# A change to a kernel

A Trainium2 kernel in raw Bass. Each change is traced through the code before it is run; then its result is given, and at the end why.

## The inputs

From the reference program:

~~~python
kernel_name = 'mk_early_fusion_d1_tok_img512_r4_da2184'
~~~

The reference program's inputs, by name, type and shape:

~~~text
x: float32 [16, 3, 224, 224]
txt: float32 [16, 128, 128]
L0_tok_W: float32 [128, 2352]
L0_tok_b: float32 [128]
L0_tok_class_token: float32 [1, 128]
L0_tok_pos_embed: float32 [65, 128]
L0_attn_Wqk: float32 [128, 256]
L0_attn_bqk: float32 [256]
L0_attn_lepe_w: float32 [128, 1, 3]
L0_attn_lepe_b: float32 [128]
L0_ffn_gate_w: float32 [8, 128]
L0_ffn_biases: float32 [8]
L0_ffn_w1: float32 [8, 128, 256]
L0_ffn_w3: float32 [8, 128, 256]
L0_ffn_w2: float32 [8, 256, 128]
L0_ffn_sw1: float32 [128, 256]
L0_ffn_sw3: float32 [128, 256]
L0_ffn_sw2: float32 [256, 128]
~~~

## The kernel

This version passes the check below. Parts that the changes do not touch are left out, as marked.

~~~python
import numpy as np
import concourse.bass as bass
from concourse import mybir
from contextlib import ExitStack
F32 = mybir.dt.float32
F32R = mybir.dt.float32r
BF16 = mybir.dt.bfloat16
I32 = mybir.dt.int32
U32 = mybir.dt.uint32
ALU = mybir.AluOpType
ACT = mybir.ActivationFunctionType
AX = mybir.AxisListType
P = 128
B, CH, IMG, GRID = 16, 3, 224, 8
PATCH = IMG // GRID
IN_D = CH * PATCH * PATCH
KB = IN_D // P
KR = IN_D - KB * P
D = 128
NP_, NT = GRID * GRID, 128
SEQ = 1 + NP_ + NT
NTOK = B * SEQ
H, HD = 8, 16
G = B // 2
LN_EPS, Z_EPS = 1e-5, 1e-6
E, HID = 8, 256
J = 3 * G + 1
CLS = J - 1
NID = J * P
CAP = 3328
TILES = (2 * NTOK - E) // P + E
ROW = D + 1
BIG = 1 << 20
U = 8
SLOTS = 2
FIRST = [(0, 4), (4, 9), (9, 14), (14, KB)]
FIRST_AT = {a: i for i, (a, _) in enumerate(FIRST)}
assert TILES % U == 0 and U % SLOTS == 0 and CAP >= NTOK + P and CAP % 256 == 0
C_ID, C_TRI, C_MASK = 0, P, 2 * P
C_COS = 3 * P
C_SIN = C_COS + 2 * HD
C_CHOICE = C_SIN + 2 * HD
C_RANK = C_CHOICE + E
C_BASE = C_RANK + E
C_ONES = C_BASE + E
C_IOTA = C_ONES + E
C_HALF = C_IOTA + TILES
C_SPLIT = C_HALF + 6
C_VALID = C_SPLIT + 4
C_BUF = C_VALID + 1
NCONST = C_BUF + U
# ... lines 52 to 80 left out
def build(nc, patches, txt, w_tok, cls, pos, wqk, bqk, small, gate_b,
          w1, w3, w2, sw1, sw3, sw2, consts, dests, out):
    xs_dram = nc.dram_tensor("xs_dram", [E * CAP + P, ROW], F32).ap()
    y_dram = nc.dram_tensor("y_dram", [2 * NID, D], F32).ap()
    ctx = ExitStack()
    with ctx:
        def sb(name, shape, dt=F32):
            return ctx.enter_context(nc.sbuf_tensor(name, shape, dt))
        def pb(name):
            return ctx.enter_context(nc.psum_tensor(name, [P, 512], F32))
        def sem(name):
            return ctx.enter_context(nc.semaphore(name))
        def sems(name, n):
            return [sem(f"{name}{i}") for i in range(n)]
# ... lines 95 to 131 left out
        att = sb("att", [P, 5, 3, 2 * D])
# ... lines 133 to 150 left out
        GATE_AT, PLACE_AT, TOTAL_AT = 400, 440, 480
# ... lines 152 to 198 left out
        YC = 6
        CHUNKS = [(a, min(a + YC, J)) for a in range(0, J, YC)]
        first_loaded = sems("first_loaded", len(FIRST))
        s_cst, s_wtok, s_cls, s_pos, s_wqk, s_bq, s_cols, s_ids, s_wexp = (
            sem(n) for n in ("s_cst", "s_wtok", "s_cls", "s_pos", "s_wqk", "s_bq", "s_cols", "s_ids", "s_wexp"))
        x_loaded, txt_loaded = sems("x_loaded", 2), sems("txt_loaded", 3)
        ones_set, turns_set, pad_set, ids_ready = sem("ones_set"), sem("turns_set"), sem("pad_set"), sem("ids_ready")
# ... lines 206 to 208 left out
        C_STAT, C_NM, C_FT, C_KVC = 1, 2, 3, 4
        C_LV, C_RS, C_ROW, C_COL, C_EX, C_SET = 1, 2, 3, 6, 7, 10
        C_ROWT, C_QK, C_QKT, C_KV = 1, 2, 3, 4
# ... lines 212 to 217 left out
        qka_done, qkb_done, exa_done, exb_done, fta_done, ftb_done = (
            sem(n) for n in ("qka_done", "qkb_done", "exa_done", "exb_done", "fta_done", "ftb_done"))
        cs_done, rr_done, ks_done = sem("cs_done"), sem("rr_done"), sem("ks_done")
        qT_done, qrT_done, qc_done, qrc_done = sem("qT_done"), sem("qrT_done"), sem("qc_done"), sem("qrc_done")
        kv_done, kst_done, kvt_done, kvm_done, ksm_done = (
# ... lines 223 to 226 left out
        sr_done, h2_done = sem("sr_done"), sem("h2_done")
# ... lines 228 to 248 left out
        def tiles_of(g):
            return list(range(3 * g, 3 * g + 3)) + ([CLS] if g == G - 1 else [])
        def rows_of(j):
            return B if j == CLS else P
# ... lines 253 to 260 left out
        SH = G + 1
# ... lines 262 to 264 left out
        EARLY = 6
# ... lines 266 to 287 left out
        def _(sp):
# ... lines 289 to 298 left out
            for g in range(1, G):
# ... lines 300 to 308 left out
                if g == 2:
                    sp.dma_start(sw13[:, 0:HID], sw1[:, :]).then_inc(s_wexp, 16)
                    sp.dma_start(sw13[:, HID:2 * HID], sw3[:, :]).then_inc(s_wexp, 16)
                    sp.dma_start(sw2_sb[:], sw2.rearrange("(k q) d -> q k d", q=P)).then_inc(s_wexp, 16)
                    sp.dma_start(w13[:, :, 0:HID], w1.rearrange("e d h -> d e h")).then_inc(s_wexp, 16)
                    sp.dma_start(w13[:, :, HID:2 * HID], w3.rearrange("e d h -> d e h")).then_inc(s_wexp, 16)
                    sp.dma_start(w2_sb[:], w2.rearrange("e (k q) d -> q e k d", q=P)).then_inc(s_wexp, 16)
            def loaded_values(name, ap, n, low, high):
                regs = [sp.alloc_register(f"{name}{i}") for i in range(n)]
# ... lines 318 to 359 left out
        def _(act):
            A = nc.scalar.activation
# ... lines 362 to 372 left out
            def inverse_log(g):
                act.wait_ge(den_done, g + 1)
                A(zl[:], bank[0 if g == G - 1 else 5][:, 0:2 * SEQ], ACT.Ln, bias=Z_EPS).then_inc(zl_done, 1)
            def inverse(g):
                act.wait_ge(zl_done, g + 1)
                after(act, ot_done, g)
                A(zr[:], zl[:], ACT.Exp, scale=-1.0).then_inc(zr_done, 1)
            def columns2(g):
                act.wait_ge(x2_turned, g + 1)
                nc.scalar.copy(x2T[:, 3 * P * g:3 * P * g + 3 * P], bank[6][:, 0:3 * P]).then_inc(x2T_done, 1)
            def columns1(g):
                act.wait_ge(xt_turned, g + 1)
                after(act, hl_done, g - 1)
                nc.scalar.copy(xT[g % 2][:, 2:2 * SEQ], bank[2][:, 0:2 * (SEQ - 1)]).then_inc(xT_done, 1)
            def scores(g):
                act.wait_ge(gate_done, g + 1)
                nc.scalar.copy(sc[:, 3 * g:3 * g + 3, :], bank[6][:, GATE_AT:GATE_AT + 3 * E].rearrange(
                    "p (j e) -> p j e", e=E)).then_inc(sc_done, 1)
            def exps_most(g):
                act.wait_ge(qka_done, g + 1)
                after(act, ftb_done, g)
                A(ex[:, 0:2, :], bank[0][:].rearrange("p (t c) -> p t c", t=2), ACT.Exp, bias=-1.0).then_inc(exa_done, 1)
            def exps_rest(g):
                act.wait_ge(qkb_done, g + 1)
                A(ex[:, 2, :], bank[1][:, 0:2 * D], ACT.Exp, bias=-1.0).then_inc(exb_done, 1)
            def centre_tap(g):
                act.wait_ge(xT_done, g + 1)
                after(act, s_done, g - 1)
                A(hl[g % 2][:], xT[g % 2][:], ACT.Identity, bias=cols[:, 3:4], scale=cols[:, 1:2]).then_inc(lc_done, 1)
            def queries(g):
                act.wait_ge(qT_done, g + 1)
                after(act, num_done, g)
                nc.scalar.copy(qq[:, 0, 1:SEQ, :].rearrange("p t b -> p (t b)"), bank[2][:, 0:2 * (SEQ - 1)]).then_inc(qc_done, 1)
            def turned_queries(g):
                act.wait_ge(qrT_done, g + 1)
                after(act, num_done, g)
                nc.scalar.copy(qq[:, 1, 1:SEQ, :].rearrange("p t b -> p (t b)"), bank[3][:, 0:2 * (SEQ - 1)]).then_inc(qrc_done, 1)
# ... lines 410 to 415 left out
            def rstd_texts(turn, first, end):
# ... lines 417 to 419 left out
                A(texts_of(rs1, first, end), texts_of(lv1, first, end), ACT.Exp, scale=-0.5).then_inc(rsx_done, 1)
            def rstd2(g):
                act.wait_ge(st2_done, g + 1)
                at = slice(3 * g, 3 * g + 3)
                A(lv2[:, at], mv2[:, at, 1], ACT.Ln, bias=LN_EPS).then_inc(lv2_done, 1)
                act.wait_ge(lv2_done, g + 1)
                A(rs2[:, at], lv2[:, at], ACT.Exp, scale=-0.5).then_inc(rs2_done, 1)
            def key_sums(g):
                act.wait_ge(kst_done, g + 1)
                for b in range(2):
                    last = A(ksm[:, b, :], mask, ACT.Copy, scale=kst[:, b:b + 1])
                last.then_inc(ksm_done, 1)
# ... lines 432 to 443 left out
            def by_turns(g):
                act.wait_ge(xrow_done, g + 1)
                after(act, kv_done, g - 1)
                for b in range(2):
                    last = A(xm[g % 2][:, b, :], xrow[g % 2][:, 0, :], ACT.Copy, scale=cst[:, C_HALF + b:C_HALF + b + 1])
                last.then_inc(xm_done, 1)
            def norm2(g):
                act.wait_ge(nm2_done, g + 1)
                for j in range(3 * g, 3 * g + 3):
                    last = A(xd[:, j, :, 0:D], hrow[:, j, :].rearrange("p (o d) -> p o d", o=1).broadcast_to([P, 2, D]),
                             ACT.Identity, bias=nm2[:, j:j + 1], scale=rs2[:, j:j + 1])
                last.then_inc(x2_done, 1)
# ... lines 456 to 461 left out
            act.wait_ge(cls_pe, C_ROWT)
            nc.scalar.copy(xclsT[:], bank[6][:, 0:B]).then_inc(cls_act, 1)
            for i in range(2):
                nc.scalar.copy(xT[i][:, 0:2], bank[6][:, 0:2]).then_inc(cls_act, 1)
            act.wait_ge(cls_pe, C_QK)
            A(ex_c[:], bank[1][0:B, 0:2 * D], ACT.Exp, bias=-1.0).then_inc(cls_act, 1)
            act.wait_ge(s_cols, 32)
            def round_w13(e):
                part = slice(e * 2 * HID, (e + 1) * 2 * HID)
                nc.scalar.copy(w13_h[:, part], w13_flat[:, part]).then_inc(wh_done, 1)
            for i in range(-1, G - 1):
                if i == 0:
                    act.wait_ge(cls_pe, C_QKT)
                    for k in range(2):
                        nc.scalar.copy(qq[:, k, 0, :], bank[6][:, 32:34]).then_inc(cls_act, 1)
                    nc.scalar.copy(kc[:], bank[6][:, 64:65]).then_inc(cls_act, 1)
                if i >= 1:
                    inverse(i - 1)
                if i >= 0:
                    exps_most(i)
                    by_turns(i)
                    exps_rest(i)
                    centre_tap(i)
                if i >= 1:
                    rstd2(i - 1)
                if i + 1 < G:
                    if i < 2:
                        rstd_texts(i + 2, i + 1, G if i == 1 else i + 2)
                    norm_texts(i + 1)
                if i >= 1:
                    norm2(i - 1)
                if i >= 0:
                    queries(i)
                if i >= 1:
                    columns2(i - 1)
                if i + 1 < G:
                    rstd1(i + 1)
                    norm_patches(i + 1)
                if i >= 0:
                    key_sums(i)
                if i >= 1:
                    scores(i - 1)
                if i >= 0:
                    turned_queries(i)
                if i + 1 < G:
                    columns1(i + 1)
                if i >= 0:
                    inverse_log(i)
            def shared_silu(c, m):
                n = shared_cols(c)[1]
                act.wait_ge(sh_up, 2 * c + m + 1)
                after(act, sh_mul, 2 * c - 1 + m)
                A(sh_s[m][:, 0:n], bank[up_banks(c, m)[0]][:, 0:n], ACT.Silu).then_inc(sh_act, 1)
            act.wait_ge(s_wexp, 96)
            act.wait_ge(tok_done, G)
            inverse(G - 2)
            exps_most(G - 1)
            exps_rest(G - 1)
            round_w13(0)
            centre_tap(G - 1)
            by_turns(G - 1)
            queries(G - 1)
            round_w13(1)
            round_w13(2)
            round_w13(3)
            key_sums(G - 1)
            rstd2(G - 2)
            turned_queries(G - 1)
            inverse_log(G - 1)
            inverse(G - 1)
            act.preload_act_table(ACT.Silu)
            norm2(G - 2)
            shared_silu(0, 0)
            act.wait_ge(s_done, G)
            nc.scalar.copy(s_col[:].rearrange("p (g b) -> p g b", b=2), s_all[:, :, 0:2]).then_inc(s_done, 1)
            columns2(G - 2)
            shared_silu(0, 1)
            act.preload_act_table_set("natural_log_exp_and_others")
            scores(G - 2)
            act.wait_ge(st2_done, G + 1)
            last_tiles = [(P, slice(3 * (G - 1), CLS)), (B, slice(CLS, J))]
            for rows, at in last_tiles:
                last = A(lv2[0:rows, at], mv2[0:rows, at, 1], ACT.Ln, bias=LN_EPS)
            last.then_inc(lv2_done, 1)
            act.wait_ge(lv2_done, G)
            for rows, at in last_tiles:
                last = A(rs2[0:rows, at], lv2[0:rows, at], ACT.Exp, scale=-0.5)
            last.then_inc(rs2_done, 1)
            act.preload_act_table(ACT.Silu)
            shared_silu(1, 0)
            shared_silu(1, 1)
            act.wait_ge(nm2_done, G)
            A(xd[:, CLS - 1, 0, 0:D], hrow[:, CLS - 1, :], ACT.Identity, bias=nm2[:, CLS - 1:CLS],
              scale=rs2[:, CLS - 1:CLS]).then_inc(x2_done, 1)
            shared_silu(2, 0)
            act.wait_ge(x2_turned, G)
            nc.scalar.copy(x2T[:, 3 * P * (G - 1):3 * P * (G - 1) + 3 * P + B], bank[6][:, 0:3 * P + B]).then_inc(x2T_done, 1)
            shared_silu(2, 1)
            act.wait_ge(gate_done, G)
            nc.scalar.copy(sc[:, 3 * (G - 1):CLS, :], bank[6][:, GATE_AT:GATE_AT + 3 * E].rearrange("p (j e) -> p j e", e=E))
            nc.scalar.copy(sc[0:B, CLS, :], bank[6][0:B, GATE_AT + 3 * E:GATE_AT + 4 * E]).then_inc(sc_done, 1)
            act.wait_ge(x2_done, G + 1)
            for j in tiles_of(G - 1):
                rows = rows_of(j)
                nc.scalar.copy(xd[0:rows, j, 1, 0:D], xd[0:rows, j, 0, 0:D]).then_inc(twice_done, 1)
            shared_silu(3, 0)
            round_w13(4)
            shared_silu(3, 1)
            round_w13(5)
            shared_silu(4, 0)
            round_w13(6)
            shared_silu(4, 1)
            shared_silu(5, 0)
            round_w13(7)
            shared_silu(5, 1)
            act.wait_ge(top_done, 1)
            A(sg[:], by_slot[:], ACT.Exp, scale=-1.0).then_inc(sg_done, 1)
            act.preload_act_table(ACT.Silu)
            def gate(n, u):
                at, q = slot(u, 0), u % 2
                act.wait_ge(up_done[at], turns(n, u, 0))
                after(act, hm_done[slot(u, 2)], turns(n, u, 2))
                A(hs[q][:], bank[2 + q][:, 0:HID], ACT.Silu).then_inc(silu_done[at], 1)
            def turned(n, u):
                at, q = slot(u, 1), (u - 1) % 2
                act.wait_ge(th_done[at], turns(n, u, 1))
                after(act, dn_done[slot(u, 3)], turns(n, u, 3))
                nc.scalar.copy(hmT[q][:], bank[4 + q][:, 0:HID].rearrange("p (m t) -> p m t", m=2)).then_inc(hmT_done[at], 1)
            def result(n, u):
                at, q, buf = slot(u, 2), u % 2, (u - 2) % U
                act.wait_ge(dn_done[at], turns(n, u, 2))
                after(act, y_sent[buf], 16 * (n - 1 if u < 2 else n))
                nc.scalar.copy(ys[buf][:], bank[6 + q][:, 0:D]).then_inc(ys_done[at], 1)
            def act_step(n, u):
                if exists(n, u, 0):
                    gate(n, u)
                if exists(n, u, 1):
                    turned(n, u)
                if exists(n, u, 2):
                    result(n, u)
            expert_steps(act, act_step, 2)
            def second_results(c):
                a = CHUNKS[c][0]
                act.wait_ge(y_loaded[1][c], 16)
                for j in range(a, weighed_by_act(c)):
                    last = A(y_rows[:, 1, j, :], y_rows[:, 1, j, :], ACT.Copy, scale=weight[:, 1, j:j + 1])
                last.then_inc(scaled, 1)
            act.wait_ge(weight_done, 1)
            shared_silu(EARLY, 0)
            shared_silu(EARLY, 1)
            shared_silu(EARLY + 1, 0)
            second_results(0)
            shared_silu(EARLY + 1, 1)
            shared_silu(EARLY + 2, 0)
            shared_silu(EARLY + 2, 1)
            for c in range(1, len(CHUNKS) - 1):
                second_results(c)
            for c in range(2, len(CHUNKS)):
                act.wait_ge(fin_done, c + 1)
                for dst, src in out_views(c)[1::2]:
# ... lines 622 to 663 left out
        def _(dve):
            V = nc.vector
            steps = [0]
            def then(ins):
                steps[0] += 1
                ins.then_inc(chain, 1)
                dve.wait_ge(chain, steps[0])
# ... lines 671 to 679 left out
            def less_mean(nm, mv, rs, rows, at):
                return V.scalar_tensor_tensor(out=nm[0:rows, at], in0=mv[0:rows, at, 0], scalar=-1.0, in1=rs[0:rows, at],
                                              op0=ALU.mult, op1=ALU.mult)
# ... lines 683 to 698 left out
            def mean2(g):
                dve.wait_ge(rs2_done, g + 1)
                less_mean(nm2, mv2, rs2, P, slice(3 * g, 3 * g + 3)).then_inc(nm2_done, 1)
            def elu_most(g):
                dve.wait_ge(exa_done, g + 1)
                after(dve, ks_done, g)
                V.scalar_tensor_tensor(out=ft[:, 0:2, :], in0=ex[:, 0:2, :], scalar=1.0,
                                       in1=bank[0][:].rearrange("p (t c) -> p t c", t=2),
                                       op0=ALU.min, op1=ALU.max).then_inc(fta_done, 1)
# ... lines 708 to 718 left out
            def turn(g):
                dve.wait_ge(cs_done, g + 1)
                after(dve, kv_done, g)
                after(dve, qrT_done, g)
                V.tensor_tensor(rr[:], cc[:], ss[:], ALU.add).then_inc(rr_done, 1)
            def heads(g):
                dve.wait_ge(kv_done, g + 1)
                after(dve, num_done, g)
                after(dve, ksm_done, g)
                V.tensor_tensor(kst[:], bank[4][:, 2 * D:2 * D + 2], kc[:].broadcast_to([P, 2]), ALU.add).then_inc(kst_done, 1)
                V.tensor_tensor(kvt[:], bank[4][:, 0:2 * D].rearrange("p (b c) -> p b c", b=2),
                                mask.rearrange("p (o c) -> p o c", o=1).broadcast_to([P, 2, D]), ALU.mult).then_inc(kvt_done, 1)
                dve.wait_ge(kvt_done, g + 1)
                V.tensor_tensor(kvm[:], kvt[:], kv_c[:].rearrange("p (o c) -> p o c", o=1).broadcast_to([P, 2, D]),
                                ALU.add).then_inc(kvm_done, 1)
            def tap_before(g):
                x, y, n = xT[g % 2], hl[g % 2], 2 * (SEQ - 1)
                dve.wait_ge(lc_done, g + 1)
                V.scalar_tensor_tensor(out=y[:, 2:2 + n], in0=x[:, 0:n], scalar=cols[:, 0:1], in1=y[:, 2:2 + n],
                                       op0=ALU.mult, op1=ALU.add).then_inc(tap_done, 1)
            def tap_behind(g):
                x, y, n = xT[g % 2], hl[g % 2], 2 * (SEQ - 1)
                dve.wait_ge(tap_done, g + 1)
                V.scalar_tensor_tensor(out=y[:, 0:n], in0=x[:, 2:2 + n], scalar=cols[:, 2:3], in1=y[:, 0:n],
                                       op0=ALU.mult, op1=ALU.add).then_inc(hl_done, 1)
            def attended(g):
                dve.wait_ge(zr_done, g + 1)
                dve.wait_ge(num_done, g + 1)
                V.tensor_tensor(ot[:], bank[4][:, 0:2 * SEQ], zr[:], ALU.mult).then_inc(ot_done, 1)
            def mixed(g):
                dve.wait_ge(ot_done, g + 1)
                dve.wait_ge(hl_done, g + 1)
                V.tensor_tensor(s_all[:, g, :], ot[:], hl[g % 2][:], ALU.add).then_inc(s_done, 1)
            def second_rows(g):
                dve.wait_ge(sr_done, g + 1)
                at = slice(3 * g, 3 * g + 3)
                V.tensor_tensor(hrow[:, at, :], bank[3][:, 0:3 * D].rearrange("p (t d) -> p t d", t=3), hrow[:, at, :],
                                ALU.add).then_inc(h2_done, 1)
            def second_stats(g):
                dve.wait_ge(h2_done, g + 1)
                tile_stats(st2, mv2, [3 * g, 3 * g + 1, 3 * g + 2], bs2, seen2).then_inc(st2_done, 1)
            def raw_best(g):
                for j in tiles_of(g):
                    V.max(raw8[:, j, :], sc[:, j, :]).then_inc(raw_done, 1)
            def choices(g):
                tiles = tiles_of(g)
                a, b, n = 3 * g, (J if g == G - 1 else 3 * g + 3), len(tiles)
                dve.wait_ge(sc_done, g + 1)
                then(V.tensor_tensor(scb[:, a:b, :], sc[:, a:b, :],
                                     gateb_sb[:].rearrange("p (o e) -> p o e", o=1).broadcast_to([P, n, E]), ALU.add))
                for j in tiles:
                    last = V.max(mx8[:, j, :], scb[:, j, :])
                if g < G - 1:
                    raw_best(g)
                then(last)
                for j in tiles:
                    last = V.max_index(ix8[:, j, :], mx8[:, j, :], scb[:, j, :])
                then(last)
                then(V.tensor_tensor(pick[:, a:b], cst[:, C_CHOICE:C_CHOICE + E].rearrange("p (o k e) -> p o k e", o=1, k=1)
                                     .broadcast_to([P, n, 2, E]),
                                     ix8[:, a:b, 0:2].rearrange("p j (k e) -> p j k e", e=1).broadcast_to([P, n, 2, E]),
                                     ALU.is_equal))
                if g == G - 1:
                    then(V.tensor_scalar(pick[:, CLS], pick[:, CLS], cst[:, C_VALID:C_VALID + 1], None, ALU.mult))
                then(V.tensor_tensor(bc[g][:, 1:1 + n, :], pick[:, a:b, 0, :], pick[:, a:b, 1, :], ALU.add))
                after_this = total[:] if g == G - 1 else bc[g + 1][:, 0, :]
                first = 0 if g > 0 else 1
                with nc.allow_low_precision(reason="whole numbers up to 25"):
                    V.tensor_reduce(after_this, bc[g][:, first:1 + n, :].rearrange("p j e -> p e j"), AX.X, ALU.add
                                    ).then_inc(both_done, 1)
            def positions(g):
                a, b = 3 * g, (J if g == G - 1 else 3 * g + 3)
                n = b - a
                dve.wait_ge(place_done, g + 1)
                V.tensor_tensor(prod[:, a:b], pick[:, a:b],
                                bank[6][:, PLACE_AT:PLACE_AT + n * E].rearrange("p (j k e) -> p j k e", k=1, e=E)
                                .broadcast_to([P, n, 2, E]), ALU.mult).then_inc(pr_done, 1)
                dve.wait_ge(pr_done, g + 1)
                V.tensor_reduce(pos_2[:, a:b, :], prod[:, a:b], AX.X, ALU.add).then_inc(slots_done, 1)
                dve.wait_ge(slots_done, g + 1)
                with nc.allow_low_precision(reason="whole numbers below 2 ** 24"):
                    V.tensor_reduce(pos_i[:, a:b, 0], pos_2[:, a:b, :], AX.X, ALU.min)
                    V.tensor_reduce(pos_i[:, a:b, 1], pos_2[:, a:b, :], AX.X, ALU.max).then_inc(pos_done, 1)
# ... lines 802 to 842 left out
            for i in range(G - 1):
                if i >= 1:
                    mean1(i)
                    heads(i - 1)
                    tap_behind(i - 1)
                if i == 1:
                    for g in range(4, G):
# ... lines 850 to 859 left out
                elu_rest(i)
                if i == 0:
                    mean_texts(2, 1, 2)
                if i >= 2:
                    positions(i - 2)
                if i >= 1:
                    mean2(i - 1)
                if i == 1:
                    mean_texts(3, 2, G)
                turn_parts(i)
                if i + 1 < G:
                    patch_rows(i + 1)
                turn(i)
                if i + 1 < G:
                    patch_stats(i + 1)
                tap_before(i)
                if i == 0:
                    text_stats(2)
                    text_stats(3)
            def shared_mul(c, m):
                n = shared_cols(c)[1]
                dve.wait_ge(sh_act, 2 * c + m + 1)
                if m == 0:
                    after(dve, sh_down, c)
                V.tensor_tensor(sh_h[m][:, 0:n], sh_s[m][:, 0:n], bank[up_banks(c, m)[1]][:, 0:n], ALU.mult
                                ).then_inc(sh_mul, 1)
            def shared_add(c):
                dve.wait_ge(sh_down, c + 1)
                if c < G:
                    V.tensor_tensor(hrow[:, 3 * c:3 * c + 3, :], bank[3][:, 0:3 * D].rearrange("p (t d) -> p t d", t=3),
                                    hrow[:, 3 * c:3 * c + 3, :], ALU.add).then_inc(sh_add, 1)
                else:
                    V.tensor_tensor(hrow[0:B, CLS, :], bank[3][0:B, 0:D], hrow[0:B, CLS, :], ALU.add).then_inc(sh_add, 1)
            def remainder_w13(e):
                dve.wait_ge(wh_done, e + 1)
                part = slice(e * 2 * HID, (e + 1) * 2 * HID)
                V.tensor_tensor(w13_l[:, part], w13_flat[:, part], w13_h[:, part], ALU.subtract).then_inc(wl_done, 1)
            def per_tile(ap):
                return ap.rearrange("p (j o) -> p j o", o=1).broadcast_to([P, ap.shape[1], E])
            def every_tile(ap):
                return ap.rearrange("p (o e) -> p o e", o=1).broadcast_to([P, TILES, E])
            iota = cst[:, C_IOTA:C_IOTA + TILES]
            mean1(G - 1)
            heads(G - 2)
            tap_behind(G - 2)
            choices(G - 3)
            attended(G - 2)
            mixed(G - 2)
            elu_most(G - 1)
            elu_rest(G - 1)
            turn_parts(G - 1)
            second_rows(G - 2)
            turn(G - 1)
            tap_before(G - 1)
            second_stats(G - 2)
            heads(G - 1)
            mean2(G - 2)
            positions(G - 3)
            tap_behind(G - 1)
            attended(G - 1)
            mixed(G - 1)
            remainder_w13(0)
            second_rows(G - 1)
            remainder_w13(1)
            second_stats(G - 1)
            shared_mul(0, 0)
            dve.wait_ge(sr_done, G + 1)
            V.tensor_tensor(hrow[0:B, CLS, :], bank[3][0:B, 3 * D:4 * D], hrow[0:B, CLS, :], ALU.add).then_inc(h2_done, 1)
            dve.wait_ge(h2_done, G + 1)
            tile_stats(st2, mv2, [CLS], bs2, seen2).then_inc(st2_done, 1)
            shared_mul(0, 1)
            choices(G - 2)
            dve.wait_ge(rs2_done, G)
            dve.wait_ge(st2_done, G + 1)
            for rows, at in ((P, slice(3 * (G - 1), CLS)), (B, slice(CLS, J))):
                last = less_mean(nm2, mv2, rs2, rows, at)
            last.then_inc(nm2_done, 1)
            dve.wait_ge(nm2_done, G)
            for j in (CLS - 3, CLS - 2, CLS):
                rows = rows_of(j)
                last = V.tensor_scalar(xd[0:rows, j, 0, 0:D], hrow[0:rows, j, :], rs2[0:rows, j:j + 1], nm2[0:rows, j:j + 1],
                                       ALU.mult, ALU.add)
            last.then_inc(x2_done, 1)
            positions(G - 2)
            shared_add(0)
            shared_mul(1, 0)
            shared_mul(1, 1)
            remainder_w13(2)
            remainder_w13(3)
            shared_mul(2, 0)
            shared_add(1)
            shared_mul(2, 1)
            choices(G - 1)
            shared_mul(3, 0)
            positions(G - 1)
            V.tensor_tensor(tab_p[:], bank[6][:, TOTAL_AT:TOTAL_AT + E], cst[:, C_BASE:C_BASE + E], ALU.add).then_inc(ends_done, 1)
            then(V.tensor_scalar(ti[:, 0, :], bank[6][:, TOTAL_AT:TOTAL_AT + E], float(P - 1), None, ALU.add))
            then(V.tensor_scalar(ti[:, 1, :], ti[:, 0, :], 7, None, ALU.arith_shift_right))
            then(V.tensor_copy(tf[:], ti[:, 1, :]))
            shared_add(2)
            V.tensor_scalar(t_w[:], tf[:], float(-P), float(CAP), ALU.mult, ALU.add)
            then(V.tensor_tensor_scan(te[:], cst[:, C_ONES:C_ONES + E], tf[:], 0.0, ALU.mult, ALU.add))
            then(V.tensor_tensor(ge[:], per_tile(iota), every_tile(te[:]), ALU.is_ge))
            shared_mul(3, 1)
            then(V.tensor_tensor(gn[:], ge[:], every_tile(t_w[:]), ALU.mult))
            then(V.tensor_reduce(t_s[:], gn[:], AX.X, ALU.add))
            then(V.scalar_tensor_tensor(out=t_r[:], in0=iota, scalar=float(P), in1=t_s[:], op0=ALU.mult, op1=ALU.add))
            V.tensor_scalar(tab_r[:], t_r[:], float(E * CAP), None, ALU.min).then_inc(tab_done, 1)
            shared_mul(4, 0)
            shared_add(3)
            shared_mul(4, 1)
            then(V.tensor_reduce(t_e[:], ge[:], AX.X, ALU.add))
            dve.wait_ge(tab_done, 1)
            V.tensor_scalar(tab_e[:], t_e[:], float(E - 1), float(2 * D), ALU.min, ALU.mult).then_inc(tab_done, 1)
            shared_add(4)
            for k in range(2):
                last = V.tensor_scalar(t_n[:, k, :], cst[:, C_BUF:C_BUF + U], te[:, E - 2 + k:E - 1 + k], None, ALU.add)
            then(last)
            then(V.tensor_copy(tab_n[:], t_n[:]))
            then(V.tensor_scalar(tab_n[:], tab_n[:], 3, None, ALU.arith_shift_right))
            V.tensor_scalar(tab_n[:], tab_n[:], 4, None, ALU.logical_shift_left).then_inc(tab_done, 1)
            shared_mul(5, 0)
            remainder_w13(4)
            shared_mul(5, 1)
            raw_best(G - 1)
            then(V.tensor_tensor(swap[:], ix8[:, :, 0], ix8[:, :, 1], ALU.is_gt))
            dve.wait_ge(raw_done, J)
            then(V.tensor_scalar(keep[:], swap[:], -1.0, 1.0, ALU.mult, ALU.add))
            best = raw8[:, :, 0:2].rearrange("p j k -> p k j")
            V.tensor_tensor(part[:, 0], best, keep[:].rearrange("p (k j) -> p k j", k=1).broadcast_to([P, 2, J]), ALU.mult)
            then(V.tensor_tensor(part[:, 1], best[:, ::-1, :], swap[:].rearrange("p (k j) -> p k j", k=1)
                                 .broadcast_to([P, 2, J]), ALU.mult))
            V.tensor_tensor(by_slot[:], part[:, 0], part[:, 1], ALU.add).then_inc(top_done, 1)
            for e in range(5, E):
                remainder_w13(e)
            shared_add(5)
            def weights(step):
                if step == 2:
                    dve.wait_ge(sg_done, 1)
                    then(V.tensor_scalar(sg[:], sg[:], 1.0, None, ALU.add))
                if step == 3:
                    then(V.reciprocal(sg[:], sg[:]))
                if step == 4:
                    then(V.tensor_tensor(mx[:], sg[:, 0, :], sg[:, 1, :], ALU.add))
                if step == 5:
                    then(V.reciprocal(mx[:], mx[:]))
                if step == 6:
                    for k in range(2):
                        last = V.tensor_tensor(weight[:, k, :], sg[:, k, :], mx[:], ALU.mult)
                    last.then_inc(weight_done, 1)
            def untransposed(n, u):
                q = u % 2
                dve.wait_ge(tx_done[slot(u, 0)], turns(n, u, 0))
                after(dve, up_done[slot(u, 2)], turns(n, u, 2))
                V.tensor_copy(xsT_h[q][:], bank[q][:, 0:P]).then_inc(xh_done, 1)
                dve.wait_ge(xh_done, U * n + u + 1)
                V.tensor_tensor(xsT_l[q][:], bank[q][:, 0:P], xsT_h[q][:], ALU.subtract
                                ).then_inc(xsT_done[slot(u, 0)], 1)
            def gated(n, u):
                at, q, buf = slot(u, 2), u % 2, (u - 2) % U
                after(dve, y_sent[buf], 16 * (n - 1 if u < 2 else n))
                V.tensor_copy(goal[buf][:], xs[buf][:, D:ROW])
                dve.wait_ge(silu_done[at], turns(n, u, 2))
                after(dve, th_done[slot(u, 4)], turns(n, u, 4))
                V.tensor_tensor(hm[q][:], hs[q][:], bank[2 + q][:, HID:2 * HID], ALU.mult).then_inc(hm_done[at], 1)
            def dve_step(n, u):
                if exists(n, u, 0):
                    untransposed(n, u)
                if exists(n, u, 2):
                    gated(n, u)
                if n == 0:
                    weights(u)
            expert_steps(dve, dve_step, 2)
            def first_results(c):
                a, b = CHUNKS[c]
                rows = rows_of(a)
                dve.wait_ge(y_loaded[0][c], 16)
                for j in range(a, b):
                    last = V.scalar_tensor_tensor(
                        out=hrow[0:rows, j, :], in0=y_rows[0:rows, 0, j, :], scalar=weight[0:rows, 0, j:j + 1],
                        in1=hrow[0:rows, j, :], op0=ALU.mult, op1=ALU.add)
                last.then_inc(fin_first, 1)
# ... lines 1042 to 1057 left out
            first_results(0)
            shared_mul(EARLY, 0)
            shared_mul(EARLY, 1)
            first_results(1)
            shared_mul(EARLY + 1, 0)
            shared_add(EARLY)
            first_results(2)
            all_results(0)
            shared_mul(EARLY + 1, 1)
            dve.wait_ge(sh_add, EARLY + 1)
            first_results(3)
            shared_mul(EARLY + 2, 0)
            dve.wait_ge(fin_first, 4)
            shared_add(EARLY + 1)
            shared_mul(EARLY + 2, 1)
            all_results(1)
            shared_add(EARLY + 2)
            dve.wait_ge(sh_add, EARLY + 3)
            first_results(4)
# ... lines 1077 to 1080 left out
        def _(pe):
            M, T = nc.tensor.matmul, nc.tensor.transpose
# ... lines 1083 to 1111 left out
            def project_rest(g):
                after(pe, ftb_done, g)
                project_tile(bank[1][:, 0:2 * D], text_cols(xT[g % 2], 2 + P, 1)).then_inc(qkb_done, 1)
            def mixed_rows(g):
                pe.wait_ge(s_done, g + 1)
                pe.wait_ge(qrc_done, g + 1)
                T(bank[3][:, 0:P], s_all[:, g, 2:2 + P], ident)
                for b in range(2):
                    last = T(bank[3][:, P * (1 + b):P * (2 + b)], text_cols(s_all[:, g, :], 2 + P, b), ident)
                last.then_inc(sr_done, 1)
            def mixed_cls():
                pe.wait_ge(s_done, G + 1)
                pe.wait_ge(h2_done, G)
                T(bank[3][0:B, 3 * P:4 * P], s_col[:], ident).then_inc(sr_done, 1)
# ... lines 1126 to 1130 left out
            def turn_queries(g):
# ... lines 1132 to 1139 left out
                last.then_inc(ks_done, 1)
            def turn_turned(g):
                after(pe, h2_done, g)
                if g == 0:
                    pe.wait_ge(hp_done, 2)
                feature_rows(bank[3], rr).then_inc(qrT_done, 1)
            def sums(g):
                pe.wait_ge(rr_done, g + 1)
                pe.wait_ge(xm_done, g + 1)
                after(pe, ot_done, g)
# ... lines 1150 to 1154 left out
            def attend(g):
                pe.wait_ge(qc_done, g + 1)
                pe.wait_ge(kvm_done, g + 1)
                pe.wait_ge(ksm_done, g + 1)
                after(pe, zl_done, g)
                den = bank[0 if g == G - 1 else 5]
                for b in range(2):
                    last = M(of_batch(den[:, 0:2 * SEQ], b), ksm[:, b, :], qq[:, 0, :, b], start=True, stop=True)
                last.then_inc(den_done, 1)
                pe.wait_ge(qrc_done, g + 1)
                for b in range(2):
                    last = M(of_batch(bank[4][:, 0:2 * SEQ], b), kvm[:, b, :], qq[:, 1, :, b], start=True, stop=True)
                last.then_inc(num_done, 1)
            def turn_second(g):
                pe.wait_ge(x2_done, g + 2 if g == G - 1 else g + 1)
                after(pe, pr_done, g)
                for t, j in enumerate(tiles_of(g)):
                    rows = rows_of(j)
                    last = T(bank[6][:, P * t:P * t + rows], xd[0:rows, j, 0, 0:D], ident[0:rows, 0:rows])
                last.then_inc(x2_turned, 1)
            def gate(g):
                pe.wait_ge(x2T_done, g + 1)
                for t, j in enumerate(tiles_of(g)):
                    rows = rows_of(j)
                    last = M(bank[6][0:rows, GATE_AT + E * t:GATE_AT + E * t + E], x2T[:, P * j:P * j + rows], gate_sb,
                             start=True, stop=True)
                last.then_inc(gate_done, 1)
            def place(g):
                n = len(tiles_of(g))
                pe.wait_ge(both_done, g + 1)
                ps = bank[6][:, PLACE_AT:PLACE_AT + n * E]
                M(ps, tri_b[:], bc[g][:, 1:1 + n, :], start=True, stop=False)
                M(ps, ones_b[0:1, :], base_b[:, 0:n, :], start=False, stop=False)
                if g > 0:
                    M(ps, ones_b[:], bc[g][:, 0:1, :].broadcast_to([P, n, E]), start=False, stop=False)
                for t in range(n - 1):
                    last = M(bank[6][:, PLACE_AT + (t + 1) * E:PLACE_AT + n * E], ones_b[:],
                             bc[g][:, 1 + t:2 + t, :].broadcast_to([P, n - 1 - t, E]), start=False, stop=(t == n - 2))
                if g == G - 1:
                    last = M(bank[6][:, TOTAL_AT:TOTAL_AT + E], ones_b[:], total[:], start=True, stop=True)
                last.then_inc(place_done, 1)
# ... lines 1196 to 1221 left out
            for i in range(1, G - 1):
# ... lines 1223 to 1225 left out
                if i >= 2:
                    turn_second(i - 2)
                sums(i - 1)
                turn_turned(i - 1)
                if i >= 2:
                    gate(i - 2)
                turn_rows(i)
                attend(i - 1)
# ... lines 1234 to 1236 left out
                mixed_rows(i - 1)
                project_rest(i)
                if i + 1 < G:
                    tokens(i + 1, 1)
                if i >= 2:
                    place(i - 2)
                if i + 1 < G:
                    tokens(i + 1, 2)
            def shared_up(c, m):
                at, n = shared_cols(c)
                first, second = up_banks(c, m)
                after(pe, sh_mul, 2 * c + m - 2)
                if c == 0 and m == 0:
                    pe.wait_ge(hp_done, G)
                    pe.wait_ge(zl_done, G - 1)
                if c == 0 and m == 1:
                    pe.wait_ge(ftb_done, G)
                if c == 1 and m == 0:
                    pe.wait_ge(ot_done, G)
                x = x2T[:, at:at + n]
                M(bank[second][:, 0:n], sw13[:, HID + P * m:HID + P * m + P], x, start=True, stop=True)
                if c == 0 and m == 1:
                    pe.wait_ge(qc_done, G)
                M(bank[first][:, 0:n], sw13[:, P * m:P * m + P], x, start=True, stop=True).then_inc(sh_up, 1)
            def shared_down(c):
                n = shared_cols(c)[1]
                after(pe, sh_add, c)
                if c == 0:
                    pe.wait_ge(h2_done, G + 1)
                pe.wait_ge(sh_mul, 2 * c + 2)
                for t in range(max(n // P, 1)):
                    rows = min(n, P)
                    for m in range(2):
                        last = M(bank[3][0:rows, D * t:D * t + D], sh_h[m][:, P * t:P * t + rows], sw2_sb[:, m, :],
                                 start=(m == 0), stop=(m == 1))
                last.then_inc(sh_down, 1)
            tokens(G - 1, 3)
            turn_queries(G - 2)
            turn_second(G - 3)
            sums(G - 2)
            turn_turned(G - 2)
            gate(G - 3)
            turn_rows(G - 1)
            attend(G - 2)
            project_most(G - 1)
            project_rest(G - 1)
            pe.wait_ge(s_wexp, 96)
            turn_queries(G - 1)
            mixed_rows(G - 2)
            place(G - 3)
            shared_up(0, 0)
            sums(G - 1)
            turn_turned(G - 1)
            attend(G - 1)
            shared_up(0, 1)
            mixed_rows(G - 1)
            shared_up(1, 0)
            turn_second(G - 2)
            mixed_cls()
            gate(G - 2)
            shared_up(1, 1)
            shared_down(0)
            shared_up(2, 0)
            place(G - 2)
            shared_up(2, 1)
            shared_down(1)
            turn_second(G - 1)
            gate(G - 1)
            shared_up(3, 0)
            shared_down(2)
            place(G - 1)
            shared_up(3, 1)
            shared_up(4, 0)
            shared_up(4, 1)
            shared_down(3)
            shared_up(5, 0)
            shared_down(4)
            shared_up(5, 1)
            shared_down(EARLY - 1)
            pe.wait_ge(sh_add, EARLY)
            pe.wait_ge(tab_done, 2)
            at_regs = [[pe.alloc_register(f"at_w2_{k}_{u}") for u in range(U)] for k in range(2)]
            def expert_at(n, u, back):
                t = U * n + u - back
                return pe.snap(at_regs[t // U % 2][t % U], min_val=0, max_val=(E - 1) * 2 * D)
            def transposed(n, u):
                q = u % 2
                if u == 0:
                    pe.reg_load(at_regs[n % 2], tab_e[0:1, U * n:U * n + U])
                pe.wait_ge(xs_loaded[u], 16 * n + 16)
                T(bank[q][:, 0:P], xs[u][:, 0:D], ident).then_inc(tx_done[slot(u, 0)], 1)
            def up(n, u):
                at, q = slot(u, 2), u % 2
                first = expert_at(n, u, 2)
                pe.wait_ge(xsT_done[at], turns(n, u, 2))
                terms = [(xsT_h, w13_h), (xsT_h, w13_l), (xsT_l, w13_h)]
                for i, (x, w) in enumerate(terms):
                    last = M(bank[2 + q][:, 0:2 * HID], x[q][:], w[:, bass.ds(first * 2, 2 * HID)],
                             start=(i == 0), stop=(i == 2))
                last.then_inc(up_done[at], 1)
            def hidden(n, u):
                at, q = slot(u, 3), (u - 1) % 2
                pe.wait_ge(hm_done[at], turns(n, u, 3))
                for m in range(2):
                    last = T(bank[4 + q][:, P * m:P * m + P], hm[q][:, P * m:P * m + P], ident)
                last.then_inc(th_done[at], 1)
            def down(n, u):
                at, q = slot(u, 4), u % 2
                w = w2_sb[:].rearrange("p e k d -> p (e k d)")
                first = expert_at(n, u, 4)
                pe.wait_ge(hmT_done[at], turns(n, u, 4))
                after(pe, ys_done[slot(u, 6)], turns(n, u, 6))
                for m in range(2):
                    last = M(bank[6 + q][:, 0:D], hmT[q][:, m, :], w[:, bass.ds(first + m * D, D)],
                             start=(m == 0), stop=(m == 1))
                last.then_inc(dn_done[at], 1)
            def pe_step(n, u):
                if exists(n, u, 2):
                    up(n, u)
                if exists(n, u, 0):
                    transposed(n, u)
# ... lines 1358 to 1362 left out
            expert_steps(pe, pe_step, 4)
            shared_up(EARLY, 0)
            for k in range(SLOTS):
                pe.wait_ge(ys_done[k], TILES // SLOTS)
            for c in range(EARLY, SH):
                shared_up(c, 1)
                if c + 1 < SH:
                    shared_up(c + 1, 0)
                shared_down(c)
_OUT = (NTOK, D)
def kernel(x, txt, L0_tok_W, L0_tok_b, L0_tok_class_token, L0_tok_pos_embed, L0_attn_Wqk, L0_attn_bqk,
# ... lines 1374 to 1398 left out
    args = [nc.dram_tensor(k, a.shape, mybir.dt.from_np(a.dtype), kind="ExternalInput").ap()
            for k, a in arrays.items()]
    args.append(nc.dram_tensor("out_tokens", _OUT, F32, kind="ExternalOutput").ap())
# ... lines 1402 to 1405 left out
~~~

## The check

Each version is built for the chip and then run in the instruction-level simulator with its race detector on. The run must end, and the outputs must be finite and agree with the reference within bounds. A version can fail by a data race, a semaphore race, a deadlock, NaN or inf, wrong values, a read of memory that it has not written, or a refusal by the build. The simulator fills memory that was never written with NaN and refuses most reads of bytes that still belong to an earlier tile.

## Change 1, to the kernel above

~~~diff
--- before.py
+++ after.py
@@ -505,6 +505,8 @@
                     turned_queries(i)
                 if i + 1 < G:
                     columns1(i + 1)
+                if i == G - 2:
+                    centre_tap(G - 1)
                 if i >= 0:
                     inverse_log(i)
             def shared_silu(c, m):
@@ -518,26 +520,25 @@
             exps_most(G - 1)
             exps_rest(G - 1)
             round_w13(0)
-            centre_tap(G - 1)
+            round_w13(1)
+            queries(G - 1)
             by_turns(G - 1)
-            queries(G - 1)
-            round_w13(1)
             round_w13(2)
-            round_w13(3)
+            turned_queries(G - 1)
+            rstd2(G - 2)
             key_sums(G - 1)
-            rstd2(G - 2)
-            turned_queries(G - 1)
+            norm2(G - 2)
             inverse_log(G - 1)
             inverse(G - 1)
+            columns2(G - 2)
             act.preload_act_table(ACT.Silu)
-            norm2(G - 2)
             shared_silu(0, 0)
+            scores(G - 2)
             act.wait_ge(s_done, G)
             nc.scalar.copy(s_col[:].rearrange("p (g b) -> p g b", b=2), s_all[:, :, 0:2]).then_inc(s_done, 1)
-            columns2(G - 2)
             shared_silu(0, 1)
+            round_w13(3)
             act.preload_act_table_set("natural_log_exp_and_others")
-            scores(G - 2)
             act.wait_ge(st2_done, G + 1)
             last_tiles = [(P, slice(3 * (G - 1), CLS)), (B, slice(CLS, J))]
             for rows, at in last_tiles:
@@ -550,13 +551,15 @@
             act.preload_act_table(ACT.Silu)
             shared_silu(1, 0)
             shared_silu(1, 1)
+            shared_silu(2, 0)
+            round_w13(4)
             act.wait_ge(nm2_done, G)
             A(xd[:, CLS - 1, 0, 0:D], hrow[:, CLS - 1, :], ACT.Identity, bias=nm2[:, CLS - 1:CLS],
               scale=rs2[:, CLS - 1:CLS]).then_inc(x2_done, 1)
-            shared_silu(2, 0)
+            shared_silu(2, 1)
             act.wait_ge(x2_turned, G)
             nc.scalar.copy(x2T[:, 3 * P * (G - 1):3 * P * (G - 1) + 3 * P + B], bank[6][:, 0:3 * P + B]).then_inc(x2T_done, 1)
-            shared_silu(2, 1)
+            round_w13(5)
             act.wait_ge(gate_done, G)
             nc.scalar.copy(sc[:, 3 * (G - 1):CLS, :], bank[6][:, GATE_AT:GATE_AT + 3 * E].rearrange("p (j e) -> p j e", e=E))
             nc.scalar.copy(sc[0:B, CLS, :], bank[6][0:B, GATE_AT + 3 * E:GATE_AT + 4 * E]).then_inc(sc_done, 1)
@@ -564,15 +567,13 @@
             for j in tiles_of(G - 1):
                 rows = rows_of(j)
                 nc.scalar.copy(xd[0:rows, j, 1, 0:D], xd[0:rows, j, 0, 0:D]).then_inc(twice_done, 1)
+            round_w13(6)
             shared_silu(3, 0)
-            round_w13(4)
             shared_silu(3, 1)
-            round_w13(5)
+            round_w13(7)
             shared_silu(4, 0)
-            round_w13(6)
             shared_silu(4, 1)
             shared_silu(5, 0)
-            round_w13(7)
             shared_silu(5, 1)
             act.wait_ge(top_done, 1)
             A(sg[:], by_slot[:], ACT.Exp, scale=-1.0).then_inc(sg_done, 1)
@@ -903,6 +904,7 @@
             heads(G - 2)
             tap_behind(G - 2)
             choices(G - 3)
+            tap_before(G - 1)
             attended(G - 2)
             mixed(G - 2)
             elu_most(G - 1)
@@ -910,77 +912,80 @@
             turn_parts(G - 1)
             second_rows(G - 2)
             turn(G - 1)
-            tap_before(G - 1)
             second_stats(G - 2)
             heads(G - 1)
             mean2(G - 2)
+            tap_behind(G - 1)
+            remainder_w13(0)
             positions(G - 3)
-            tap_behind(G - 1)
+            remainder_w13(1)
             attended(G - 1)
             mixed(G - 1)
-            remainder_w13(0)
+            remainder_w13(2)
             second_rows(G - 1)
-            remainder_w13(1)
+            shared_mul(0, 0)
             second_stats(G - 1)
-            shared_mul(0, 0)
             dve.wait_ge(sr_done, G + 1)
             V.tensor_tensor(hrow[0:B, CLS, :], bank[3][0:B, 3 * D:4 * D], hrow[0:B, CLS, :], ALU.add).then_inc(h2_done, 1)
+            shared_mul(0, 1)
             dve.wait_ge(h2_done, G + 1)
             tile_stats(st2, mv2, [CLS], bs2, seen2).then_inc(st2_done, 1)
-            shared_mul(0, 1)
             choices(G - 2)
+            shared_add(0)
+            shared_mul(1, 0)
             dve.wait_ge(rs2_done, G)
             dve.wait_ge(st2_done, G + 1)
             for rows, at in ((P, slice(3 * (G - 1), CLS)), (B, slice(CLS, J))):
                 last = less_mean(nm2, mv2, rs2, rows, at)
             last.then_inc(nm2_done, 1)
+            shared_mul(1, 1)
+            positions(G - 2)
             dve.wait_ge(nm2_done, G)
             for j in (CLS - 3, CLS - 2, CLS):
                 rows = rows_of(j)
                 last = V.tensor_scalar(xd[0:rows, j, 0, 0:D], hrow[0:rows, j, :], rs2[0:rows, j:j + 1], nm2[0:rows, j:j + 1],
                                        ALU.mult, ALU.add)
             last.then_inc(x2_done, 1)
-            positions(G - 2)
-            shared_add(0)
-            shared_mul(1, 0)
-            shared_mul(1, 1)
-            remainder_w13(2)
             remainder_w13(3)
             shared_mul(2, 0)
+            shared_mul(2, 1)
+            remainder_w13(4)
             shared_add(1)
-            shared_mul(2, 1)
             choices(G - 1)
-            shared_mul(3, 0)
             positions(G - 1)
             V.tensor_tensor(tab_p[:], bank[6][:, TOTAL_AT:TOTAL_AT + E], cst[:, C_BASE:C_BASE + E], ALU.add).then_inc(ends_done, 1)
+            shared_add(2)
+            shared_mul(3, 0)
+            shared_mul(3, 1)
+            remainder_w13(5)
             then(V.tensor_scalar(ti[:, 0, :], bank[6][:, TOTAL_AT:TOTAL_AT + E], float(P - 1), None, ALU.add))
             then(V.tensor_scalar(ti[:, 1, :], ti[:, 0, :], 7, None, ALU.arith_shift_right))
             then(V.tensor_copy(tf[:], ti[:, 1, :]))
-            shared_add(2)
+            shared_mul(4, 0)
+            shared_add(3)
+            shared_mul(4, 1)
             V.tensor_scalar(t_w[:], tf[:], float(-P), float(CAP), ALU.mult, ALU.add)
             then(V.tensor_tensor_scan(te[:], cst[:, C_ONES:C_ONES + E], tf[:], 0.0, ALU.mult, ALU.add))
             then(V.tensor_tensor(ge[:], per_tile(iota), every_tile(te[:]), ALU.is_ge))
-            shared_mul(3, 1)
+            remainder_w13(6)
             then(V.tensor_tensor(gn[:], ge[:], every_tile(t_w[:]), ALU.mult))
             then(V.tensor_reduce(t_s[:], gn[:], AX.X, ALU.add))
             then(V.scalar_tensor_tensor(out=t_r[:], in0=iota, scalar=float(P), in1=t_s[:], op0=ALU.mult, op1=ALU.add))
             V.tensor_scalar(tab_r[:], t_r[:], float(E * CAP), None, ALU.min).then_inc(tab_done, 1)
-            shared_mul(4, 0)
-            shared_add(3)
-            shared_mul(4, 1)
+            shared_add(4)
+            shared_mul(5, 0)
+            shared_mul(5, 1)
+            remainder_w13(7)
             then(V.tensor_reduce(t_e[:], ge[:], AX.X, ALU.add))
             dve.wait_ge(tab_done, 1)
             V.tensor_scalar(tab_e[:], t_e[:], float(E - 1), float(2 * D), ALU.min, ALU.mult).then_inc(tab_done, 1)
-            shared_add(4)
+            shared_add(5)
             for k in range(2):
                 last = V.tensor_scalar(t_n[:, k, :], cst[:, C_BUF:C_BUF + U], te[:, E - 2 + k:E - 1 + k], None, ALU.add)
             then(last)
             then(V.tensor_copy(tab_n[:], t_n[:]))
             then(V.tensor_scalar(tab_n[:], tab_n[:], 3, None, ALU.arith_shift_right))
             V.tensor_scalar(tab_n[:], tab_n[:], 4, None, ALU.logical_shift_left).then_inc(tab_done, 1)
-            shared_mul(5, 0)
-            remainder_w13(4)
-            shared_mul(5, 1)
             raw_best(G - 1)
             then(V.tensor_tensor(swap[:], ix8[:, :, 0], ix8[:, :, 1], ALU.is_gt))
             dve.wait_ge(raw_done, J)
@@ -990,9 +995,6 @@
             then(V.tensor_tensor(part[:, 1], best[:, ::-1, :], swap[:].rearrange("p (k j) -> p k j", k=1)
                                  .broadcast_to([P, 2, J]), ALU.mult))
             V.tensor_tensor(by_slot[:], part[:, 0], part[:, 1], ALU.add).then_inc(top_done, 1)
-            for e in range(5, E):
-                remainder_w13(e)
-            shared_add(5)
             def weights(step):
                 if step == 2:
                     dve.wait_ge(sg_done, 1)
@@ -1280,20 +1282,20 @@
             attend(G - 2)
             project_most(G - 1)
             project_rest(G - 1)
-            pe.wait_ge(s_wexp, 96)
+            place(G - 3)
             turn_queries(G - 1)
             mixed_rows(G - 2)
-            place(G - 3)
+            pe.wait_ge(s_wexp, 96)
             shared_up(0, 0)
+            turn_turned(G - 1)
             sums(G - 1)
-            turn_turned(G - 1)
+            shared_up(0, 1)
             attend(G - 1)
-            shared_up(0, 1)
+            turn_second(G - 2)
+            gate(G - 2)
             mixed_rows(G - 1)
             shared_up(1, 0)
-            turn_second(G - 2)
             mixed_cls()
-            gate(G - 2)
             shared_up(1, 1)
             shared_down(0)
             shared_up(2, 0)
@@ -1302,13 +1304,13 @@
             shared_down(1)
             turn_second(G - 1)
             gate(G - 1)
+            shared_down(2)
             shared_up(3, 0)
-            shared_down(2)
             place(G - 1)
             shared_up(3, 1)
             shared_up(4, 0)
+            shared_down(3)
             shared_up(4, 1)
-            shared_down(3)
             shared_up(5, 0)
             shared_down(4)
             shared_up(5, 1)
~~~

### Trace

1. Hunks in order.
 - ACT loop: `centre_tap(G - 1)` runs in trip G-2, before `inverse_log` (xT, hl, lc_done).
 - ACT tail: `by_turns`, `queries`, `turned_queries`, `rstd2`, `norm2`, `columns2`, `scores` and the `round_w13` calls move (banks 2, 3, 6; x2_done, wh_done).
 - ACT later hunks: `shared_silu(2, *)` and `round_w13(4..7)` move.
 - DVE tail: `tap_before(G - 1)` goes ahead of `attended(G - 2)`; `positions`, `shared_mul`, `shared_add` and `remainder_w13` are interleaved anew.
 - PE tail: `place(G - 3)` goes before `turn_queries(G - 1)`; `turn_turned(G - 1)` goes before `sums(G - 1)`; `shared_up(0, 1)` before `attend(G - 1)`; `turn_second(G - 2)` and `gate(G - 2)` before `mixed_rows(G - 1)`; `shared_down(2)` and `shared_down(3)` earlier.

2. G is 8. Does early `centre_tap(7)` overwrite live hl[1]? It waits xT_done 8, produced by `columns1(7)` just before, and has `after(act, s_done, g - 1)` with g-1 = 6. By its uses `after` takes a count; its body is left out. Six mixes cover `mixed(5)`, the last reader of hl[1]. `tap_before(7)` waits lc_done 8 and `tap_behind(7)` waits tap_done 8. The buffer is protected.

3. ACT rounding: `remainder_w13(0)`, `(1)`, `(2)` wait wh_done 1, 2, 3, supplied by the first three rounds. Rounds 3 to 7 remain in numerical order and each remainder waits e+1. Every remainder still occurs once, so wl_done keeps its total.

4. Can bank 6 collide with `turn_second(6)` moved up? It waits x2_done 7 (from `norm2(6)`) and `after(pe, pr_done, g)` with 6, which is `positions(5)`. `gate(6)` waits x2T_done 7, after `columns2(6)` has read the bank. `place(6)` needs both_done 7, hence `choices(6)`, hence sc_done 7. These accesses have an ordering chain.

5. Can that order deadlock? PE `gate(6)` needs ACT `columns2(6)`, which follows `inverse_log(7)` and `inverse(7)`. Those need den_done 8, from `attend(7)`, already issued before `turn_second(6)`, and ot_done 7, from `attended(6)`. `norm2(6)` needs `mean2(6)`, which follows `heads(7)` on DVE; kv_done 8 comes from `sums(7)`, also earlier on PE. No cycle appears.

6. `shared_up(0, 1)` before `attend(7)`: it waits ftb_done 8, and before its second matmul `pe.wait_ge(qc_done, G)`. `queries(7)` needs qT_done 8 and num_done 7, both from earlier PE work. `up_banks` is not printed, so exact bank ownership is not read off here.

7. `turn_turned(7)` before `sums(7)`: who makes rr ready? Its printed body is `after(pe, h2_done, g)`, a wait only for g == 0, then `feature_rows(bank[3], rr).then_inc(qrT_done, 1)`. It reads rr. The producer is DVE `turn`: `V.tensor_tensor(rr[:], cc[:], ss[:], ALU.add).then_inc(rr_done, 1)`. The printed PE wait for it is in `sums`: `pe.wait_ge(rr_done, g + 1)`. Previously `sums(7)` ran first and covered `turn_turned(7)`. Now rr_done 8 is waited on after the read has been issued.

8. Does another wait cover it? `turn_turned(7)` waits h2_done 7, which comes from `second_rows(6)`. On DVE that line is directly before `turn(7)`, so it fires before the rr add is complete. The PE calls just before are `turn_queries(7)`, `mixed_rows(6)`, the s_wexp wait and `shared_up(0, 0)`. `mixed_rows(6)` waits s_done 7 and qrc_done 7; `shared_up(0, 0)` waits hp_done 8 and zl_done 7. None signals `turn(7)`. `turn_queries` is partly left out, but in the loop it belongs ahead of rr. `feature_rows` is also partly left out; its call passes only a bank and a source, with no g or count from which to form the wait.

9. The reverse guard does not help: `after(dve, qrT_done, g)` in `turn(7)` asks for 7, satisfied by `turn_turned(6)`. So DVE may write rr while PE transposes it, or PE may read group 6's rr. The Trainium skill's overview says the engines run independently and only semaphores order them, so PE queue order against the later `sums` gives nothing.

10. Remaining PE and DVE places: `shared_down(2)` wants sh_mul 6 and sh_add 2, and DVE issues `shared_mul(2, 1)` and `shared_add(1)` before `choices(7)`. `shared_down(3)` wants sh_mul 8 and sh_add 3, both available before `shared_mul(4, 0)`. `shared_add(5)` needs down 5, whose sh_mul 12 precedes it on DVE. x2_done reaches 9 only after both last producers. No hang is seen.

11. Ranking: the unguarded read of rr in `turn_turned(7)` is the first fault. The two accesses have no happens-before edge on any schedule, so the race detector should report it ahead of any comparison of values. Hidden waiting inside `feature_rows` is the only residual doubt. Forecast: a data race on rr.

Verdict before the run: it fails with a data race (chance of passing: 5 in 100).

### Result

The version failed with a data race.

~~~text
RaceCondition: Single-core race (core 0)
READ(att) without proper synchronization with prior op WRITE(att) which is DVE instruction #322, but this READ is only synchronized with DVE instructions through #321.
Prior Instruction I-2714 : DVE TensorTensor wait:S[qrT_done]>=7 out=[dt.float32@att_set+3072:[[3840, 128], [1, 768]]] in=[dt.float32@att_set+1536:[[3840, 128], [1, 768]], dt.float32@att_set+2304:[[3840, 128], [1, 768]]] op=AluOpType.add  update:S[rr_done]++1
Current Instruction I-4207 :  PE Matmult wait:S[h2_done]>=7 out=[dt.float32@bank3_set:[[512, 128], [1, 128]]] in=[dt.float32@cst_set:[[555, 128], [1, 128]], dt.float32@att_set+3072:[[3840, 128], [1, 128]]] start_tensor_calc=True stop_tensor_calc=True is_transpose=True tile_size=(128, 128) tile_position=(0, 0) 
~~~

## Trying a fix

Step 7 found it. DVE I-2714 is the add in `turn(7)`, writing att+3072 (rr) and raising rr_done; PE I-4207 is the transpose in `turn_turned(7)`, waiting only h2_done>=7. The repair supplies rr_done 8 before that read and keeps the new call order.

~~~diff
--- before.py
+++ after.py
@@ -1288,4 +1288,5 @@
             pe.wait_ge(s_wexp, 96)
             shared_up(0, 0)
+            pe.wait_ge(rr_done, G)
             turn_turned(G - 1)
             sums(G - 1)
~~~

The eighth rr_done comes from `turn(7)`, so the transposes start after the add. That add needs only `turn_queries(7)`, `mixed_rows(6)` and older PE work, all issued earlier, so the wait adds no cycle and raises no count. The printed bank, `sh_mul`, `sh_add` and `wh_done` chains recount well. What remains is left-out buffer sharing that the moved rounding and shared steps could disturb. A pass is likely. Chance of passing: 85 in 100.

The patched version passed the check.

The pass confirms that the one-line wait removes the race and that no second fault shows in the simulator; the patched version was not run on a chip. It cures the fault and keeps the whole change. "That add needs only" is too narrow: `dve.wait_ge(exa_done, g + 1)` in `elu_most(G - 1)`, ahead on DVE, also needs ACT. The part on `turn_queries(7)` rests on left-out lines.

## Why change 1 failed

The deciding rule, from the architecture page of the Trainium skill, is that engines run in parallel and only semaphores order them. Before the change `sums(G - 1)` came first, and its `pe.wait_ge(rr_done, g + 1)` held the PE queue, so the transposes behind it were covered as well. A chip could transpose stale or half-written rr (not run).

The trace in hindsight. The forecast before the run was right. Step 7 decided it by finding the wait inside `sums`, now behind the reader, and steps 8 and 9 closed the other routes.

The remark in step 8 on `turn_queries` rested on left-out lines, and so did its reading of `feature_rows`. The message settles that no hidden wait covers the read. Step 6 could not read `up_banks`. The pass of the patched version settles, for the simulator, that the moved `shared_up(0, 1)` and the other reorderings in steps 2 to 6 and 10 neither race nor hang.

To carry over. When calls on one engine's queue are swapped, list the waits inside the call that used to run first and check whether the call now ahead of it reads, or writes over, data those waits covered. Then compare its remaining waits with the position of the producer or last reader on the other engine, since a signal from the instruction just before that one does not cover it.
